# A change to a kernel

A Trainium2 kernel in raw Bass. Each change is traced through the code before it is run; then its result is given, and at the end why.

## The inputs

From the reference program:

~~~python
kernel_name = 'mk_adaln_ffn_d1_seqx_r8_1b8680'
~~~

The reference program's inputs, by name, type and shape:

~~~text
x: float32 [128, 32, 512]
itok_B_0_23: int32 [128]
L0_cond_W: float32 [512, 512]
L0_cond_b: float32 [512]
L0_cond_lora_As: float32 [32, 512, 16]
L0_cond_lora_Bs: float32 [32, 16, 512]
L0_ffn_qweight_gu: uint32 [64, 2752]
L0_ffn_qzeros_gu: uint32 [4, 344]
L0_ffn_scales_gu: float32 [4, 2752]
L0_ffn_g_idx_gu: int32 [512]
L0_ffn_qweight_down: uint32 [172, 512]
L0_ffn_qzeros_down: uint32 [10, 64]
L0_ffn_scales_down: float32 [10, 512]
L0_ffn_g_idx_down: int32 [1376]
~~~

## The kernel

This version passes the check below. Parts that the changes do not touch are left out, as marked.

~~~python
from contextlib import ExitStack
import concourse.bass as bass
from concourse import mybir
F32 = mybir.dt.float32
F32R = mybir.dt.float32r
BF16 = mybir.dt.bfloat16
I32 = mybir.dt.int32
U32 = mybir.dt.uint32
ALU = mybir.AluOpType
ACT = mybir.ActivationFunctionType
AX_X = mybir.AxisListType.X
P = 128
D = 512
KT = D // P
F = 1376
FT = -(-F // P)
BATCHES, T = 128, 32
SLOTS, R = 32, 16
TOKENS = BATCHES * T
TN = 512
NT = TOKENS // TN
TILE_BATCHES = TN // T
LB = P // R
LN = LB * T
LG = TN // LN
LORA_SCALE = 2.0
NIBBLES = 8
GU_GROUPS = D // P
D_GROUPS = F // P
BANKS = 4
HI, MID, LO = 0, 32, 64
PARTS = 96
Q_SLOTS = 3
# ... lines 34 to 41 stand in the diff
GATHER_AT = 4
GATHER_FIRST = 6
GATHER_SPLIT_AT = 6
LORA_AT = 9
def width(m):
    return min(P, F - m * P)
class BankOrder:
    def __init__(self):
        self.turn, self.fills, self.freed = 0, 0, [0] * BANKS
        self.parts = {}
    def add(self, part, names, repeats=1):
        assert repeats == 1 or len(names) % BANKS == 0
        places, uses, fills = {}, [0] * BANKS, 0
        for n, name in enumerate(names):
            bank = (self.turn + n) % BANKS
            if name is not None:
                fills += 1
                places[name] = (bank, self.fills + fills, self.freed[bank] + uses[bank])
                uses[bank] += 1
        self.parts[part] = (places, fills, uses)
        self.turn += len(names) * repeats
        self.fills += fills * repeats
        self.freed = [a + b * repeats for a, b in zip(self.freed, uses)]
    def bank(self, part, name):
        return self.parts[part][0][name][0]
    def filled(self, part, name, turn=0):
        places, fills, _ = self.parts[part]
        return turn * fills + places[name][1]
    def free(self, part, name, turn=0):
        places, _, uses = self.parts[part]
        bank, _, before = places[name]
        return turn * uses[bank] + before
    def taken(self, part, name, turn=0):
        return self.free(part, name, turn) + 1
def prologue_products():
    zero = [("zero", m, half) for m in range(FT) for half in range(2)]
    return zero[:2 * EARLY] + [("ranks",)] + zero[2 * EARLY:]
def tile_products(grouped, part):
    names = []
    for m in range(FT):
        if part == "first":
# ... lines 83 to 95 stand in the diff
    if not grouped:
        order.add("weights", [(what, m, half) for m in range(FT) for half in range(2)
                              for what in ("zero", "scale")])
    order.add("first", tile_products(grouped, "first"))
    order.add("loop", tile_products(grouped, "loop"), NT - 2)
# ... lines 101 to 107 stand in the diff
        def sem(name):
            return ctx.enter_context(nc.semaphore(name))
        gu_w = sb("gu_w", [P, FT, 2, KT, P], F32R)
        d_hi = sb("d_hi", [P, FT, D], F32R)
        d_lo = sb("d_lo", [P, FT, D], F32R)
# ... lines 113 to 117 left out
        res = sb("res", [P, KT, TN])
# ... lines 119 to 127 left out
        ranks = sb("ranks", [P, TN])
        ranks_hi = sb("ranks_hi", [P, TN], F32R)
        ranks_lo = sb("ranks_lo", [P, TN], F32R)
        acc = sb("acc", [P, 2, 2, TN])
        h_hi = sb("h_hi", [P, 2, TN], F32R)
        h_lo = sb("h_lo", [P, 2, TN], F32R)
        q_d_sb = sb("q_d_sb", [P, D_SLOTS, D], U32)
# ... lines 135 to 161 stand in the diff
        q_buffers = [buffer.rearrange("p a n -> p (a n)").bitcast(U32)
                     for buffer in (q_gu_sb, w_new, acc[:, 0], q_d_sb)]
# ... lines 164 to 167 left out
        qz_d_loaded = sem("qz_d_loaded")
        s_d_loaded = sem("s_d_loaded")
        columns_loaded = sem("columns_loaded")
# ... lines 171 to 173 left out
        a_loaded = sem("a_loaded")
        b_loaded = sem("b_loaded")
# ... lines 176 to 181 stand in the diff
        indices_made = sem("indices_made")
        constants_made = sem("constants_made")
# ... lines 184 to 186 left out
        member_gu_made = sem("member_gu_made")
        member_d_made = sem("member_d_made")
        form_known = sem("form_known")
# ... lines 190 to 196 left out
        d_hi_made = sem("d_hi_made")
# ... lines 198 to 200 left out
        res_made = sem("res_made")
# ... lines 202 to 212 left out
        h_lo_made = sem("h_lo_made")
        h_used = sem("h_used")
        down_filled = sem("down_filled")
# ... lines 216 to 221 stand in the diff
            odd = engine.value_load(odd_rows_i[0:1, 0:1], min_val=0, max_val=D)
            with engine.If(odd < 1):
# ... lines 224 to 242 left out
        def split_of(part, m):
            n, step = KT // SPLIT_STEPS, m - SPLIT_AT
# ... lines 245 to 255 left out
        def make_member(engine, settle, columns, groups, made):
            idx, wrap = gidx_float[:, columns], member[:, columns]
            settle(engine.tensor_copy(idx, gidx_sb[:, columns]))
            settle(engine.tensor_scalar(wrap, idx, 0.0, float(groups), ALU.is_lt, ALU.mult))
            settle(engine.tensor_tensor(idx, idx, wrap, ALU.add))
            settle(engine.tensor_scalar(idx, idx, 0.0, float(groups - 1), ALU.max, ALU.min))
            engine.tensor_scalar(member[:, columns], idx, group[0:PARTS, 0:1], None,
                                 ALU.is_equal).then_inc(made, 1)
# ... lines 264 to 271 left out
        def _(sp):
# ... lines 273 to 288 left out
            def load_q_down(grouped, order, m):
# ... lines 290 to 293 left out
                rows = width(m) // NIBBLES
                src = q_d[m * P // NIBBLES:m * P // NIBBLES + rows, :]
                sp.dma_start(q_d_sb[0:width(m), m % D_SLOTS, :],
                             src.unsqueeze(1).to_broadcast([rows, NIBBLES, D])
                             ).then_inc(qd_loaded[m % D_SLOTS], 16)
            sp.dma_start(slots_sb[:], slots).then_inc(slots_loaded, 16)
            sp.dma_start(gidx_sb[:, 0:D], gidx_gu.to_broadcast([PARTS, D])).then_inc(gidx_gu_loaded, 16)
            for k in range(KT):
                sp.dma_start(x_in[:, k, :], xT[k * P:(k + 1) * P, 0:TN]).then_inc(x0_loaded[k], 16)
                sp.dma_start(wc_in[k], wcT[k * P:(k + 1) * P, :]).then_inc(wc_loaded[k], 16)
# ... lines 304 to 310 stand in the diff
            for m, between in enumerate((3, 1, 6, 3, 2, 1)):
                for _ in range(between):
                    b = next(batches)
# ... lines 314 to 324 stand in the diff
                b = TILE_BATCHES - SP_B + m - EARLY
                if b < TILE_BATCHES:
                    gather_b(sp, b, slot_of(sp, 0, b))
                if m == EARLY:
                    for part in (HI, MID, LO):
                        sp.dma_start(scale_in[part:part + D_GROUPS, :], s_d).then_inc(s_d_loaded, 16)
# ... lines 331 to 340 stand in the diff
                            wait_taken(order, "prologue", ("zero", (FT - 1) // Q_SLOTS * Q_SLOTS, 1))
                        elif m >= 2:
                            wait_taken(order, "weights", ("zero", m - 2, 1))
                        load_q("weights", m)
                        for half in range(2):
# ... lines 346 to 348 left out
                            else:
                                sp.wait_ge(s_gu_made, i)
                            for part in (HI, MID, LO):
                                sp.dma_start(scale_in[part:part + GU_GROUPS, 0:width(m)],
                                             s_gu[:, columns_of(half, m)]).then_inc(s_gu_loaded, 16)
                            wait_taken(order, "weights", ("scale", m, half))
                            sp.dma_start(gu_w[:, m, half, :, 0:width(m)].bitcast(F32),
# ... lines 356 to 365 stand in the diff
                            load_q_down(grouped, order, m)
                            if m == 0:
                                sp.wait_ge(a_lo_made, LG)
                                sp.wait_ge(b_lo_made, 1)
# ... lines 370 to 373 left out
                    else:
                        if part == "loop":
                            sp.wait_ge(a_lo_made, LG * (t + 1))
                            sp.wait_ge(b_lo_made, t + 1)
                            gather(t + 1, range(GATHER_FIRST))
                        store(t - 1)
                        if part == "loop":
                            gather(t + 1, range(GATHER_FIRST, TILE_BATCHES))
                            load_x(t + 1)
# ... lines 383 to 396 stand in the diff
            pool.affine_select(out=mask[:], in_=mask[:], compare_op=ALU.is_ge, fill=0.0, base=0,
                               pattern=[[-R, LB], [0, T]], channel_multiplier=1).then_inc(mask_made, 1)
            pool.wait_ge(mask_made, 2)
            pool.affine_select(out=mask[:], in_=mask[:], compare_op=ALU.is_ge, fill=0.0, base=R - 1,
                               pattern=[[R, LB], [0, T]], channel_multiplier=-1).then_inc(mask_made, 1)
            steps = [0]
            def settle(instruction):
                steps[0] += 1
                instruction.then_inc(pool_step, 1)
# ... lines 406 to 412 stand in the diff
                    pool.tensor_tensor(by_rank(a_lo[:, g]), by_slot(g), by_rank(a_hi[:, g].bitcast(F32)),
                                       ALU.subtract).then_inc(a_lo_made, 1)
            def b_low(t):
                pool.wait_ge(adapters_hi_made, (LG + 1) * (t + 1))
                pool.tensor_tensor(b_lo[:], b_in[:], b_hi[:].bitcast(F32),
                                   ALU.subtract).then_inc(b_lo_made, 1)
            def ranks_low(t):
                pool.wait_ge(ranks_hi_made, t + 1)
                pool.tensor_tensor(ranks_lo[:], ranks[:], ranks_hi[:].bitcast(F32),
# ... lines 422 to 430 stand in the diff
                    pool.wait_ge(silu_made, FT * t + m + 1)
                    pool.wait_ge(taken[order.bank(part, name)], order.taken(part, name, turn))
                    pool.tensor_tensor(a[:, 1], a[:, 0], a[:, 1], ALU.mult).then_inc(h_made, 1)
                def h_low(t, m):
                    n = width(m)
# ... lines 436 to 449 stand in the diff
                            b_low(t + 1)
                        if grouped:
                            product(t, part, turn, m)
# ... lines 453 to 458 stand in the diff
        def _(act):
            def a_high(t):
                act.wait_ge(a_loaded, 16 * TILE_BATCHES * (t + 1))
                for g in range(LG):
                    act.activation(by_rank(a_hi[:, g]), by_slot(g), ACT.Copy).then_inc(adapters_hi_made, 1)
# ... lines 464 to 481 left out
            for n in range(NIBBLES):
                act.wait_ge(zero_unpacked, n + 1)
                act.activation(z_gu[:, n:2 * F:NIBBLES],
                               spare[n % 3].bitcast(U32)[0:GU_GROUPS, 0:2 * F // NIBBLES],
                               ACT.Copy, bias=1.0).then_inc(z_gu_made, 1)
            act.wait_ge(slots_loaded, 16)
            for b in range(TILE_BATCHES - SP_B):
                if b == LB:
                    a_high(0)
# ... lines 491 to 508 stand in the diff
                    elif part != "first":
                        act.wait_ge(h_lo_made, FT * t)
                def silu(t, part, turn, m):
                    a = acc[0:width(m), m % 2, 0]
# ... lines 513 to 521 left out
                def h_high(t, part, turn, m):
# ... lines 523 to 525 left out
                    else:
                        name = ("up", m, 0)
                        act.wait_ge(taken[order.bank(part, name)], order.taken(part, name, turn))
                    if m >= 2:
                        act.wait_ge(h_used, (FT - 1) * t + m - 1)
                    elif part != "first":
# ... lines 532 to 545 stand in the diff
                def tile(t, part, turn):
                    for m in range(FT):
                        acc_free(t, part, m)
# ... lines 549 to 560 stand in the diff
                            act.wait_ge(x_loaded, 16 * (t + 1))
                            act.activation(x_hi[:, k, :], x_in[:, k, :], ACT.Copy).then_inc(x_hi_made, 1)
                        if part != "last" and m == GATHER_SPLIT_AT:
                            a_high(t + 1)
                            b_high(t + 1)
                        silu(t, part, turn, m)
# ... lines 567 to 572 stand in the diff
                all_tiles(act, tile)
            in_both_forms(act, tiles)
        @block.vector
        def _(dve):
            steps = [0]
            def settle(instruction):
                steps[0] += 1
                instruction.then_inc(dve_step, 1)
                dve.wait_ge(dve_step, steps[0])
# ... lines 582 to 622 left out
            def cond_low(order, part, turn, t, j):
                bank = order.bank(part, ("cond", j))
                y_rest(t, j, ring[:, bank, :]).then_inc(taken[bank], 1)
            dve.wait_ge(indices_made, 1)
            settle(dve.tensor_scalar(column[:, 0:1], column[:, 0:1], 31, None, ALU.bitwise_and))
            dve.tensor_copy(group[:], column[:, 0:1])
            dve.tensor_scalar(shift[:], column[:, 1:2].bitcast(U32), 4 * (NIBBLES - 1), None,
                              ALU.bitwise_and).then_inc(constants_made, 1)
# ... lines 631 to 641 stand in the diff
                dve.wait_ge(wc_hi_made, k + 1)
                dve.tensor_tensor(wc_lo[:, k, :], wc_in[k], wc_hi[:, k, :].bitcast(F32),
                                  ALU.subtract).then_inc(wc_lo_made, 1)
# ... lines 645 to 651 left out
            dve.wait_ge(z_gu_made, NIBBLES)
            for m in range(EARLY):
                zero_weights(m)
# ... lines 655 to 667 stand in the diff
            dve.wait_ge(adapters_hi_made, LG + 1)
# ... lines 669 to 682 stand in the diff
                        n = width(m)
                        unpack_gate_up("weights", m)
                        for half in range(2):
# ... lines 686 to 691 left out
                            zero = order.bank("weights", ("zero", m, half))
# ... lines 693 to 696 left out
                            scale = order.bank("weights", ("scale", m, half))
# ... lines 698 to 701 left out
                def down_weights(m):
                    n = width(m)
                    zero, scale = [order.bank("first", (what, m)) for what in ("down zero", "down scale")]
                    q, w = q_d_sb[0:n, m % D_SLOTS], w_new[0:n, m % D_SLOTS]
                    dve.wait_ge(qd_loaded[m % D_SLOTS], 16 * (m // D_SLOTS + 1))
                    unpack(q)
                    if m >= D_SLOTS:
                        dve.wait_ge(d_lo_made, m - D_SLOTS + 1)
# ... lines 710 to 719 stand in the diff
                    a = acc[0:n, m % 2, half]
                    dve.wait_ge(taken[last], order.taken(part, (what, m, g - 1), turn))
                    dve.wait_ge(filled, order.filled(part, (what, m, g), turn))
                    dve.scalar_tensor_tensor(a, ring[0:n, bank, :], s_col[0:n, m, half, g:g + 1], a,
                                             ALU.mult, ALU.add).then_inc(taken[bank], 1)
                def product(part, turn, m):
                    n = width(m)
                    gate, up = [order.bank(part, (what, m, 0)) for what in ("gate", "up")]
                    dve.wait_ge(taken[gate], order.taken(part, ("gate", m, 0), turn))
                    dve.wait_ge(filled, order.filled(part, ("up", m, 0), turn))
# ... lines 730 to 738 stand in the diff
                    for m in range(FT):
                        if part == "first":
                            down_weights(m)
                        if grouped:
                            for g in range(1, GU_GROUPS):
# ... lines 744 to 750 stand in the diff
                            if part != "first" and m == 1:
# ... lines 752 to 756 left out
                        if part != "last" and m == LORA_AT:
                            take_ranks(order, part, turn, t + 1)
                    if part != "last":
# ... lines 760 to 766 stand in the diff
        @block.tensor
        def _(pe):
            def wait_free(order, part, name, turn=0):
                bank, before = order.bank(part, name), order.free(part, name, turn)
                if not (isinstance(before, int) and before == 0):
                    pe.wait_ge(taken[bank], before)
                return bank
# ... lines 774 to 777 left out
            def ranks_product(order, part, turn, t):
                bank = wait_free(order, part, ("ranks",), turn)
                pe.wait_ge(x_lo_made, KT * (t + 1))
                for g in range(LG):
                    pe.wait_ge(a_lo_made, LG * t + g + 1)
                    tokens = slice(g * LN, (g + 1) * LN)
# ... lines 784 to 787 left out
            def adapter_product(out, j):
                columns = slice(j * P, (j + 1) * P)
                for g in range(LG):
                    tokens = slice(g * LN, (g + 1) * LN)
                    split_product(out[:, tokens], b_hi[:, g, columns], b_lo[:, g, columns],
                                  ranks_hi[:, tokens], ranks_lo[:, tokens], False, False)
            def cond_product(order, part, turn, t, j):
                bank = wait_free(order, part, ("cond", j), turn)
                columns = slice(j * P, (j + 1) * P)
# ... lines 797 to 841 left out
            for m in range(LATE, FT):
# ... lines 843 to 849 stand in the diff
                        for half in range(2):
                            zero_product(order, "weights", m, half)
                            bank = wait_free(order, "weights", ("scale", m, half))
# ... lines 853 to 857 left out
                            mm.then_inc(filled, 1)
                    pe.wait_ge(w_moved, 16 * 2 * FT)
                def down_weight_products(m):
                    rows = slice(D + m * P, D + m * P + width(m))
                    bank = wait_free(order, "first", ("down zero", m))
# ... lines 863 to 874 stand in the diff
                    bank = wait_free(order, part, name, turn)
                    w = gu_w[:, m, half, g, 0:n]
                    pe.matmul(ring[0:n, bank, :], w, y_hi[:, g, :], start=True, stop=False)
                    pe.matmul(ring[0:n, bank, :], w, y_lo[:, g, :], start=False,
                              stop=True).then_inc(filled, 1)
                def general_product(part, turn, m, half):
                    name, n = (("gate", "up")[half], m, 0), width(m)
                    bank = wait_free(order, part, name, turn)
                    for k in range(KT):
                        w = gu_w[:, m, half, k, 0:n].bitcast(F32)
                        pe.matmul(ring[0:n, bank, :], w, y_hi[:, k, :].bitcast(F32),
                                  start=(k == 0), stop=False)
# ... lines 887 to 914 stand in the diff
                            down_weight_products(m)
                            if grouped:
                                for half in range(2):
                                    name = ("zero", m, half)
                                    pe.wait_ge(taken[order.bank("prologue", name)],
                                               order.taken("prologue", name))
                        if grouped:
# ... lines 922 to 932 stand in the diff
                        for j in range(KT):
                            cond_product(order, part, turn, t + 1, j)
                        if part == "first":
                            pe.wait_ge(d_lo_made, FT)
                        if not grouped:
                            for j in range(KT):
# ... lines 939 to 946 stand in the diff
    import numpy as np
# ... lines 948 to 953 left out
    arrays = {
# ... lines 955 to 966 left out
        "s_gu_col": s_gu[..., :full].reshape(GU_GROUPS, 2, FT - 1, P).transpose(3, 2, 1, 0),
        "s_gu_col_tail": s_gu[..., full:].transpose(2, 1, 0),
        "gidx_gu": a["L0_ffn_g_idx_gu"].reshape(1, D),
# ... lines 970 to 975 stand in the diff
    nc = bacc.Bacc("TRN2", target_bir_lowering=False, num_devices=1, dynamic_dma_scratch_size=1024)
    args = [nc.dram_tensor(name, v.shape, mybir.dt.from_np(v.dtype), kind="ExternalInput").ap()
            for name, v in arrays.items()]
    out = nc.dram_tensor("outT", (D, TOKENS), F32, kind="ExternalOutput").ap()
    adaln_ffn(nc, *args, out)
    result = run_bass_kernel_spmd(nc, [arrays], core_ids=[0])
    outT = np.asarray(result.results[0]["outT"])
    return np.ascontiguousarray(outT.T).reshape(BATCHES, T, D)
~~~

## The check

Each version is built for the chip and then run in the instruction-level simulator with its race detector on. The run must end, and the outputs must be finite and agree with the reference within bounds. A version can fail by a data race, a semaphore race, a deadlock, NaN or inf, wrong values, a read of memory that it has not written, or a refusal by the build. The simulator fills memory that was never written with NaN and refuses most reads of bytes that still belong to an earlier tile.

## Change 1, to the kernel above

~~~diff
--- before.py
+++ after.py
@@ -34,8 +34,8 @@
 EARLY = 6
 SP_B = 4
 LATE = 10
-MEMBER_CUT = FT // 2 * P
 D_SLOTS = 2
+SCALED = 2
 RES_AT = 4
 SPLIT_AT = 7
 SPLIT_STEPS = 2
@@ -83,13 +83,24 @@
             names += [("down zero", m), ("down scale", m)]
         for g in range(GU_GROUPS if grouped else 1):
             names += [("gate", m, g), ("up", m, g)]
+            if grouped and g < SCALED and (part != "first" or m >= 2):
+                names.append(("down", m, g))
         if m == LORA_AT and part != "last":
             names.append(("ranks",))
     if part == "loop":
         names += [None] * (-len(names + KT * [None]) % BANKS)
     if part != "last":
         names += [("cond", j) for j in range(KT)]
+    elif grouped:
+        names += [("down", m, j) for m in (FT, FT + 1) for j in range(SCALED)]
     return names
+def h_tile_of(part, m):
+    return m - 2 if m >= 2 else FT - 1 - m
+def additions(t, part, m):
+    if m < 0:
+        return FT * t - 2 if part != "first" else 0
+    done = min(m + 1, 2) + max(m - 2, 0) + (m > RES_AT)
+    return FT * t - 2 + done if part != "first" else max(done - 2, 0)
 def bank_order(grouped):
     order = BankOrder()
     order.add("prologue", prologue_products())
@@ -101,7 +112,7 @@
     order.add("last", tile_products(grouped, "last"))
     return order
 def adaln_ffn(nc, xT, slots, wcT, bias, lora_a, lora_b, q_gu, q_gu_tail, qz_gu, s_gu, s_gu_col,
-              s_gu_col_tail, gidx_gu, q_d, qz_d, s_d, gidx_d, outT):
+              s_gu_col_tail, gidx_gu, q_d, qz_d, s_d, s_d_col, gidx_d, outT):
     with ExitStack() as ctx:
         def sb(name, shape, dt=F32):
             return ctx.enter_context(nc.sbuf_tensor(name, shape, dt))
@@ -135,27 +146,33 @@
         q_gu_sb = sb("q_gu_sb", [P, 2, KT * P], U32)
         w_new = sb("w_new", [P, D_SLOTS, D])
         member = sb("member", [PARTS, D + F], BF16)
-        z_gu = sb("z_gu", [GU_GROUPS, 2 * F], BF16)
+        scratch = sb("scratch", [P, F])
         z_d = sb("z_d", [D_GROUPS, D], BF16)
         s_d_parts = sb("s_d_parts", [PARTS, D], BF16)
         s_col = sb("s_col", [P, FT, 2, GU_GROUPS])
+        s_d_col_sb = sb("s_d_col_sb", [P, SCALED, D_GROUPS])
         bias_sb = sb("bias_sb", [P, KT])
         shift = sb("shift", [P, 1], U32)
         group = sb("group", [P, 1])
         slots_sb = sb("slots_sb", [1, BATCHES], I32)
-        qz_d_sb = sb("qz_d_sb", [D_GROUPS, D // NIBBLES], U32)
         odd_rows = sb("odd_rows", [1, 1])
         odd_rows_i = sb("odd_rows_i", [1, 1], I32)
         column = sb("column", [P, 2], I32)
         gidx_sb = res[:].rearrange("p k n -> p (k n)").bitcast(I32)[0:PARTS, 0:D + F]
         gidx_float = gidx_sb.bitcast(F32)
-        regular = w_new[0:1, 0, :].bitcast(I32)
         qz_gu_sb = ranks[0:GU_GROUPS, 0:2 * F // NIBBLES].bitcast(U32)
+        qz_d_sb = ranks[0:D_GROUPS, TN - 2 * D // NIBBLES:TN - D // NIBBLES].bitcast(U32)
+        extremes, due = [ranks[0:1, i:i + 2 * (GU_GROUPS + FT)].rearrange("o (a m) -> o a m", a=2)
+                         for i in (2 * F // NIBBLES, TN - 2 * (GU_GROUPS + FT))]
+        extremes_due = due.bitcast(I32)
         spare = [acc[:, i // 2, i % 2, :] for i in range(4)]
         z_d_tmp = spare[2].bitcast(U32)[0:D_GROUPS, :]
         scale_in = spare[3][0:PARTS, :]
         scale_rest = spare[2].bitcast(BF16)[0:PARTS, 0:D]
         s_gu_parts = spare[1].bitcast(BF16)[0:PARTS, 0:P]
+        z_gu = scratch[0:GU_GROUPS, :].bitcast(BF16)
+        unit = [scratch[:, j * TN:(j + 1) * TN] for j in range(SCALED)]
+        early_sum = [q_gu_sb[:, j, :].bitcast(F32) for j in range(SCALED)]
         ring = ctx.enter_context(nc.psum_tensor("ring", [P, BANKS, TN], F32))
         down_ps = ctx.enter_context(nc.psum_tensor("down_ps", [P, KT, TN], F32))
         wc_in = [(q_gu_sb, q_d_sb)[k // 2][:, k % 2, :].bitcast(F32) for k in range(KT)]
@@ -176,6 +193,7 @@
         q_loaded = [sem(f"q_loaded{i}") for i in range(Q_SLOTS + 1)]
         qd_loaded = [sem(f"qd_loaded{i}") for i in range(D_SLOTS)]
         s_gu_loaded = sem("s_gu_loaded")
+        added = [sem(f"added{j}") for j in range(SCALED)]
         w_moved = sem("w_moved")
         out_stored = sem("out_stored")
         scale_in_cleared = sem("scale_in_cleared")
@@ -216,6 +234,8 @@
         out_made = sem("out_made")
         filled = sem("filled")
         taken = [sem(f"taken{b}") for b in range(BANKS)]
+        SUMS = {True: range(SCALED, KT), False: range(KT)}
+        STORES = {True: KT - SCALED + 1, False: KT}
         orders = {form: bank_order(form) for form in (True, False)}
         def in_both_forms(engine, run):
             engine.wait_ge(form_known, 1)
@@ -304,7 +324,7 @@
                 if k == 0:
                     sp.dma_start(qz_gu_sb, qz_gu).then_inc(qz_gu_loaded, 16)
             sp.dma_start(gidx_sb[:, D:D + F], gidx_d.to_broadcast([PARTS, F])).then_inc(gidx_d_loaded, 16)
-            sp.dma_start(qz_d_sb[:], qz_d).then_inc(qz_d_loaded, 16)
+            sp.dma_start(qz_d_sb, qz_d).then_inc(qz_d_loaded, 16)
             sp.wait_ge(scale_in_cleared, 1)
             sp.wait_ge(slots_loaded, 16)
             batches = iter(range(TILE_BATCHES))
@@ -314,11 +334,9 @@
                     gather_a(sp, b, slot_of(sp, 0, b))
                 if m == 0:
                     sp.wait_ge(wc_lo_made, 2)
-                elif m == 1:
-                    sp.wait_ge(form_known, 1)
                 elif m == 2:
                     sp.wait_ge(z_gu_made, NIBBLES)
-                else:
+                elif m >= Q_SLOTS:
                     wait_taken(orders[True], "prologue", ("zero", m - Q_SLOTS, 1))
                 load_q("prologue", m)
             for m in range(EARLY, FT):
@@ -331,10 +349,11 @@
                     sp.dma_start(bias_sb[:], bias).then_inc(columns_loaded, 16)
                 wait_taken(orders[True], "prologue", ("zero", m - Q_SLOTS, 1))
                 load_q("prologue", m)
+            sp.dma_start(s_d_col_sb[:], s_d_col).then_inc(columns_loaded, 16)
             sp.dma_start(s_col[:, 0:FT - 1, :, :], s_gu_col).then_inc(columns_loaded, 16)
             sp.dma_start(s_col[0:width(FT - 1), FT - 1, :, :], s_gu_col_tail).then_inc(columns_loaded, 16)
             def tiles(grouped):
-                order = orders[grouped]
+                order, split_from = orders[grouped], SUMS[grouped][0] * P
                 if not grouped:
                     for m in range(FT):
                         if m == 0:
@@ -356,10 +375,15 @@
                                          w_new[:, 0, 0:KT * width(m)].rearrange(
                                              "p (k n) -> p k n", k=KT)).then_inc(w_moved, 16)
                 def store(t):
-                    for j in range(KT):
-                        sp.wait_ge(out_made, KT * t + j + 1)
-                        sp.dma_start(outT[j * P:(j + 1) * P, bass.ds(t * TN, TN)],
-                                     res[:, j, :]).then_inc(out_stored, 16)
+                    sums, tokens = SUMS[grouped], bass.ds(t * TN, TN)
+                    if grouped:
+                        for j in range(SCALED):
+                            sp.wait_ge(added[j], FT * (t + 1))
+                        sp.dma_start(outT[0:SCALED * P, tokens].rearrange("(k p) n -> p k n", p=P),
+                                     res[:, 0:SCALED, :]).then_inc(out_stored, 16)
+                    for i, j in enumerate(sums):
+                        sp.wait_ge(out_made, len(sums) * t + i + 1)
+                        sp.dma_start(outT[j * P:(j + 1) * P, tokens], res[:, j, :]).then_inc(out_stored, 16)
                 def tile(t, part, turn):
                     if part == "first":
                         for m in range(FT):
@@ -383,14 +407,18 @@
                     if part == "last":
                         store(t)
                 all_tiles(sp, tile)
-                sp.wait_ge(out_stored, 16 * KT * NT)
+                sp.wait_ge(out_stored, 16 * STORES[grouped] * NT)
             in_both_forms(sp, tiles)
         @block.gpsimd
         def _(pool):
             pool.memset(scale_in, 0.0).then_inc(scale_in_cleared, 1)
             pool.iota(column[:, 0:1], [[0, 1]], base=0, channel_multiplier=1)
             pool.iota(column[:, 1:2], [[0, 1]], base=0, channel_multiplier=4)
-            pool.iota(regular.rearrange("o (k p) -> o k p", p=P), [[1, KT], [0, P]], base=0,
+            pool.iota(extremes_due[:, :, 0:GU_GROUPS], [[0, 2], [1, GU_GROUPS]], base=0,
+                      channel_multiplier=0)
+            pool.iota(extremes_due[:, :, GU_GROUPS:GU_GROUPS + D_GROUPS], [[0, 2], [1, D_GROUPS]], base=0,
+                      channel_multiplier=0)
+            pool.iota(extremes_due[:, :, GU_GROUPS + D_GROUPS:], [[0, 2], [1, 1]], base=D_GROUPS - 1,
                       channel_multiplier=0).then_inc(indices_made, 1)
             pool.memset(mask[:], LORA_SCALE).then_inc(mask_made, 1)
             pool.wait_ge(mask_made, 1)
@@ -406,7 +434,7 @@
                 pool.wait_ge(pool_step, steps[0])
             pool.wait_ge(constants_made, 1)
             pool.wait_ge(gidx_d_loaded, 16)
-            make_member(pool, settle, slice(D, D + MEMBER_CUT), D_GROUPS, member_d_made)
+            make_member(pool, settle, slice(D, D + F), D_GROUPS, member_d_made)
             def a_low(t):
                 for g in range(LG):
                     pool.wait_ge(adapters_hi_made, (LG + 1) * t + g + 1)
@@ -422,9 +450,8 @@
                                    ALU.subtract).then_inc(ranks_lo_made, 1)
             a_low(0)
             ranks_low(0)
-            make_member(pool, settle, slice(D + MEMBER_CUT, D + F), D_GROUPS, member_d_made)
             def tiles(grouped):
-                order = orders[grouped]
+                order, split_from = orders[grouped], SUMS[grouped][0] * P
                 def product(t, part, turn, m):
                     a = acc[0:width(m), m % 2]
                     name = ("up", m, GU_GROUPS - 1)
@@ -436,14 +463,33 @@
                     pool.wait_ge(h_hi_made, FT * t + m + 1)
                     pool.tensor_tensor(h_lo[0:n, m % 2], acc[0:n, m % 2, 1], h_hi[0:n, m % 2].bitcast(F32),
                                        ALU.subtract).then_inc(h_lo_made, 1)
+                def add(t, part, turn, m, j):
+                    sum_so_far = early_sum[j] if 2 < m <= RES_AT else res[:, j, :]
+                    before = additions(t, part, m - 1) + (m == RES_AT + 1)
+                    if not (isinstance(before, int) and before == 0):
+                        pool.wait_ge(added[j], before)
+                    bank = order.bank(part, ("down", m, j))
+                    pool.wait_ge(taken[bank], order.taken(part, ("down", m, j), turn))
+                    pool.tensor_tensor(sum_so_far, sum_so_far, unit[j], ALU.add).then_inc(added[j], 1)
+                def add_early(t, part, j):
+                    pool.wait_ge(added[j], additions(t, part, RES_AT))
+                    pool.wait_ge(res_made, t + 1)
+                    pool.tensor_tensor(res[:, j, :], res[:, j, :], early_sum[j],
+                                       ALU.add).then_inc(added[j], 1)
                 def tile(t, part, turn):
                     for m in range(FT):
                         if m >= 1:
                             h_low(t, m - 1)
+                        if grouped and m != 2 and (part != "first" or m > 2):
+                            for j in range(SCALED):
+                                if m == RES_AT + 1:
+                                    add_early(t, part, j)
+                                add(t, part, turn, m, j)
                         if part == "first":
                             n = width(m)
                             pool.wait_ge(d_hi_made, m + 1)
-                            pool.tensor_tensor(d_lo[0:n, m], w_new[0:n, m % D_SLOTS], d_hi[0:n, m].bitcast(F32),
+                            pool.tensor_tensor(d_lo[0:n, m, split_from:], w_new[0:n, m % D_SLOTS, split_from:],
+                                               d_hi[0:n, m, split_from:].bitcast(F32),
                                                ALU.subtract).then_inc(d_lo_made, 1)
                         if part != "last" and m == GATHER_SPLIT_AT:
                             a_low(t + 1)
@@ -453,6 +499,10 @@
                         if part != "last" and m == LORA_AT:
                             ranks_low(t + 1)
                     h_low(t, FT - 1)
+                    if grouped and part == "last":
+                        for m in (FT, FT + 1):
+                            for j in range(SCALED):
+                                add(t, part, turn, m, j)
                 all_tiles(pool, tile)
             in_both_forms(pool, tiles)
         @block.scalar
@@ -491,18 +541,27 @@
                 gather_b(act, b, slot_of(act, 0, b))
             b_high(0)
             ranks_high(orders[True], "prologue", 0, 0)
-            act.wait_ge(columns_loaded, 48)
+            act.wait_ge(columns_loaded, 64)
             for j in range(KT):
                 act.wait_ge(cond0_filled, j + 1)
                 round_y(j, down_ps[:, j, :])
             def tiles(grouped):
-                order = orders[grouped]
+                order, split_from = orders[grouped], SUMS[grouped][0] * P
                 def start_group(t, part, turn, m, half):
                     name = (("gate", "up")[half], m, 0)
                     bank, n = order.bank(part, name), width(m)
                     act.wait_ge(filled, order.filled(part, name, turn))
                     act.activation(acc[0:n, m % 2, half], ring[0:n, bank, :], ACT.Copy,
                                    scale=s_col[0:n, m, half, 0:1]).then_inc(taken[bank], 1)
+                def take_unit(t, part, turn, m, j):
+                    name, h_tile = ("down", m, j), h_tile_of(part, m)
+                    bank, group = order.bank(part, name), min(h_tile, D_GROUPS - 1)
+                    free = additions(t, part, -1 if m == 2 else m - 1)
+                    if not (isinstance(free, int) and free == 0):
+                        act.wait_ge(added[j], free)
+                    act.wait_ge(filled, order.filled(part, name, turn))
+                    act.activation(early_sum[j] if m == 2 else unit[j], ring[:, bank, :], ACT.Copy,
+                                   scale=s_d_col_sb[:, j, group:group + 1]).then_inc(taken[bank], 1)
                 def acc_free(t, part, m):
                     if m >= 2:
                         act.wait_ge(h_lo_made, FT * t + m - 1)
@@ -532,14 +591,14 @@
                         if m == 0:
                             act.wait_ge(h_used, (FT - 1) * t)
                         else:
-                            act.wait_ge(down_filled, KT * t)
+                            act.wait_ge(down_filled, len(SUMS[grouped]) * t)
                     act.activation(h_hi[0:n, m % 2], acc[0:n, m % 2, 1], ACT.Copy).then_inc(h_hi_made, 1)
                 def copy_residual(t, part):
                     act.wait_ge(x_lo_made, KT * (t + 1))
                     if part == "first":
-                        act.wait_ge(member_d_made, 2)
+                        act.wait_ge(form_known, 1)
                     else:
-                        act.wait_ge(out_stored, 16 * KT * t)
+                        act.wait_ge(out_stored, 16 * STORES[grouped] * t)
                     for k in range(KT):
                         c = act.activation(res[:, k, :], x_in[:, k, :], ACT.Copy)
                     c.then_inc(res_made, 1)
@@ -549,12 +608,18 @@
                         if grouped:
                             for half in range(2):
                                 start_group(t, part, turn, m, half)
+                            if part != "first" or m >= 2:
+                                take_unit(t, part, turn, m, 0)
                         if m >= 1:
                             h_high(t, part, turn, m - 1)
+                        if grouped and (part != "first" or m >= 2):
+                            for j in range(1, SCALED):
+                                take_unit(t, part, turn, m, j)
                         if part == "first":
                             n, name = width(m), ("down scale", m)
                             act.wait_ge(taken[order.bank(part, name)], order.taken(part, name))
-                            act.activation(d_hi[0:n, m], w_new[0:n, m % D_SLOTS], ACT.Copy).then_inc(d_hi_made, 1)
+                            act.activation(d_hi[0:n, m, split_from:], w_new[0:n, m % D_SLOTS, split_from:],
+                                           ACT.Copy).then_inc(d_hi_made, 1)
                         if m == RES_AT:
                             copy_residual(t, part)
                         for k in split_of(part, m):
@@ -567,6 +632,10 @@
                         if part != "last" and m == LORA_AT:
                             ranks_high(order, part, turn, t + 1)
                     h_high(t, part, turn, FT - 1)
+                    if grouped and part == "last":
+                        for m in (FT, FT + 1):
+                            for j in range(SCALED):
+                                take_unit(t, part, turn, m, j)
                     if part != "last":
                         for j in range(KT):
                             cond_high(order, part, turn, j)
@@ -631,11 +700,6 @@
             dve.wait_ge(constants_made, 1)
             dve.wait_ge(gidx_gu_loaded, 16)
             make_member(dve, settle, slice(0, D), GU_GROUPS, member_gu_made)
-            dve.wait_ge(member_gu_made, 1)
-            odd = gidx_float[0:1, 0:D]
-            settle(dve.tensor_tensor(odd, odd, regular, ALU.not_equal))
-            settle(dve.reduce_sum(odd_rows[:], odd, axis=AX_X))
-            dve.tensor_copy(odd_rows_i[:], odd_rows[:]).then_inc(form_known, 1)
             for k in range(KT):
                 dve.wait_ge(x_hi_made, k + 1)
                 x_low(k)
@@ -655,13 +719,26 @@
             dve.wait_ge(qz_d_loaded, 16)
             z_columns = z_d_tmp.rearrange("g (c n) -> g c n", n=NIBBLES)
             for n in range(NIBBLES):
-                z = dve.tensor_scalar(z_columns[:, :, n], qz_d_sb[:], 4 * n, 15, ALU.logical_shift_right,
+                z = dve.tensor_scalar(z_columns[:, :, n], qz_d_sb, 4 * n, 15, ALU.logical_shift_right,
                                       ALU.bitwise_and)
             settle(z)
             dve.tensor_scalar(z_d[:], z_d_tmp, 1.0, None, ALU.add).then_inc(z_d_made, 1)
             dve.wait_ge(z_d_made, 1)
             dve.wait_ge(s_d_loaded, 48)
             split_scale(s_d_parts[:], s_d_made)
+            dve.wait_ge(member_gu_made, 1)
+            dve.wait_ge(member_d_made, 1)
+            for i, extreme in enumerate((ALU.max, ALU.min)):
+                place = 0
+                for start, tiles_of, rows in ((0, KT, P), (D, FT - 1, P), (D + (FT - 1) * P, 1, width(FT - 1))):
+                    e = dve.tensor_reduce(extremes[:, i, place:place + tiles_of],
+                                          gidx_float[0:1, start:start + tiles_of * rows].rearrange(
+                                              "o (m p) -> o m p", p=rows), AX_X, extreme)
+                    place += tiles_of
+            settle(e)
+            settle(dve.tensor_tensor(extremes, extremes, extremes_due, ALU.not_equal))
+            settle(dve.reduce_sum(odd_rows[:], extremes.rearrange("o a m -> o (a m)"), axis=AX_X))
+            dve.tensor_copy(odd_rows_i[:], odd_rows[:]).then_inc(form_known, 1)
             dve.wait_ge(mask_made, 3)
             take_ranks(orders[True], "prologue", 0, 0)
             zero_weights(EARLY)
@@ -669,14 +746,14 @@
             dve.tensor_tensor(b_lo[:], b_in[:], b_hi[:].bitcast(F32), ALU.subtract).then_inc(b_lo_made, 1)
             for m in range(EARLY + 1, LATE):
                 zero_weights(m)
-            dve.wait_ge(columns_loaded, 48)
+            dve.wait_ge(columns_loaded, 64)
             for j in range(KT):
                 y_rest(0, j, down_ps[:, j, :]).then_inc(y0_made, 1)
             for m in range(LATE, FT):
                 zero_weights(m)
             before_forms = steps[0]
             def tiles(grouped):
-                order = orders[grouped]
+                order, split_from = orders[grouped], SUMS[grouped][0] * P
                 steps[0] = before_forms
                 if not grouped:
                     for m in range(FT):
@@ -710,10 +787,16 @@
                     elif m == 0 and not grouped:
                         dve.wait_ge(w_moved, 16 * 2 * FT)
                     dve.wait_ge(filled, order.filled("first", ("down zero", m)))
-                    dve.tensor_tensor(w, q, ring[0:n, zero, :], ALU.subtract).then_inc(taken[zero], 1)
+                    if grouped:
+                        dve.tensor_tensor(d_hi[0:n, m, 0:split_from], q[:, 0:split_from],
+                                          ring[0:n, zero, 0:split_from], ALU.subtract)
+                    w, q = w[:, split_from:], q[:, split_from:]
+                    dve.tensor_tensor(w, q, ring[0:n, zero, split_from:],
+                                      ALU.subtract).then_inc(taken[zero], 1)
                     dve.wait_ge(taken[zero], order.taken("first", ("down zero", m)))
                     dve.wait_ge(filled, order.filled("first", ("down scale", m)))
-                    dve.tensor_tensor(w, w, ring[0:n, scale, :], ALU.mult).then_inc(taken[scale], 1)
+                    dve.tensor_tensor(w, w, ring[0:n, scale, split_from:],
+                                      ALU.mult).then_inc(taken[scale], 1)
                 def add_group(part, turn, m, half, g):
                     what, n = ("gate", "up")[half], width(m)
                     bank, last = order.bank(part, (what, m, g)), order.bank(part, (what, m, g - 1))
@@ -730,9 +813,10 @@
                     dve.tensor_tensor(acc[0:n, m % 2, 1], acc[0:n, m % 2, 0], ring[0:n, up, :],
                                       ALU.mult).then_inc(taken[up], 1)
                 def output(t, j):
-                    if j == 0:
+                    sums = SUMS[grouped]
+                    if j == sums[0]:
                         dve.wait_ge(res_made, t + 1)
-                    dve.wait_ge(down_filled, KT * t + j + 1)
+                    dve.wait_ge(down_filled, len(sums) * t + j - sums[0] + 1)
                     dve.tensor_tensor(res[:, j, :], res[:, j, :], down_ps[:, j, :],
                                       ALU.add).then_inc(out_made, 1)
                 def tile(t, part, turn):
@@ -744,7 +828,7 @@
                                 for half in range(2):
                                     add_group(part, turn, m, half, g)
                                 j = (m - 1) * (GU_GROUPS - 1) + g - 1
-                                if part != "first" and m >= 1 and j < KT:
+                                if part != "first" and m >= 1 and j in SUMS[True]:
                                     output(t - 1, j)
                         else:
                             product(part, turn, m)
@@ -760,7 +844,7 @@
                         for j in range(KT):
                             cond_low(order, part, turn, t + 1, j)
                     else:
-                        for j in range(KT):
+                        for j in SUMS[grouped]:
                             output(t, j)
                 all_tiles(dve, tile)
             in_both_forms(dve, tiles)
@@ -843,7 +927,7 @@
                 for half in range(2):
                     zero_product(orders[True], "prologue", m, half)
             def tiles(grouped):
-                order = orders[grouped]
+                order, split_from = orders[grouped], SUMS[grouped][0] * P
                 pe.wait_ge(y0_made, KT)
                 if not grouped:
                     for m in range(FT):
@@ -863,12 +947,10 @@
                     if m == 0:
                         pe.wait_ge(member_d_made, 1)
                         pe.wait_ge(s_d_made, 1)
-                    elif m * P == MEMBER_CUT:
-                        pe.wait_ge(member_d_made, 2)
                     pe.matmul(ring[0:width(m), bank, :], member[0:D_GROUPS, rows], z_d[:],
                               start=True, stop=True).then_inc(filled, 1)
                     bank = wait_free(order, "first", ("down scale", m))
-                    pe.matmul(ring[0:width(m), bank, :], member[:, rows], s_d_parts[:],
+                    pe.matmul(ring[0:width(m), bank, split_from:], member[:, rows], s_d_parts[:, split_from:],
                               start=True, stop=True).then_inc(filled, 1)
                 def group_product(part, turn, m, half, g):
                     name, n = (("gate", "up")[half], m, g), width(m)
@@ -887,28 +969,31 @@
                         mm = pe.matmul(ring[0:n, bank, :], w, y_lo[:, k, :].bitcast(F32),
                                        start=False, stop=(k == KT - 1))
                     mm.then_inc(filled, 1)
-                def down_product(t, part, m, js):
-                    n = width(m)
-                    final = m == (FT - 1 if part == "last" else FT - 2)
+                def down_product(t, part, turn, step, js):
+                    m, sums = h_tile_of(part, step), SUMS[grouped]
+                    of_tile, n = (t if step >= 2 else t - 1), width(m)
+                    final = step == (FT + 1 if part == "last" else 1)
                     if js[0] == 0:
-                        pe.wait_ge(h_lo_made, FT * t + m + 1)
+                        pe.wait_ge(h_lo_made, FT * of_tile + m + 1)
                         if part == "first":
                             pe.wait_ge(d_lo_made, m + 1)
                     for j in js:
                         columns = slice(j * P, (j + 1) * P)
+                        if j not in sums:
+                            bank = wait_free(order, part, ("down", step, j), turn)
+                            w = d_hi[0:n, m, columns]
+                            pe.matmul(ring[:, bank, :], w, h_hi[0:n, m % 2], start=True, stop=False)
+                            pe.matmul(ring[:, bank, :], w, h_lo[0:n, m % 2], start=False,
+                                      stop=True).then_inc(filled, 1)
+                            continue
                         if m == 0 and part != "first":
-                            pe.wait_ge(out_made, KT * (t - 1) + j + 1)
+                            pe.wait_ge(out_made, len(sums) * (t - 1) + j - sums[0] + 1)
                         mm = split_product(down_ps[:, j, :], d_hi[0:n, m, columns], d_lo[0:n, m, columns],
                                            h_hi[0:n, m % 2], h_lo[0:n, m % 2], m == 0, final)
                         if final:
                             mm.then_inc(down_filled, 1)
                     if not final and js[-1] == KT - 1:
                         mm.then_inc(h_used, 1)
-                def down_products(t, part, m, js):
-                    if m >= 2:
-                        down_product(t, part, m - 2, js)
-                    elif part == "loop" or part == "last":
-                        down_product(t - 1, "loop", FT - 1 - m, js)
                 def tile(t, part, turn):
                     for m in range(FT):
                         if part == "first":
@@ -922,11 +1007,13 @@
                             for g in range(GU_GROUPS):
                                 for half in range(2):
                                     group_product(part, turn, m, half, g)
-                                down_products(t, part, m, [g])
+                                if part != "first" or m >= 2:
+                                    down_product(t, part, turn, m, [g])
                         else:
                             for half in range(2):
                                 general_product(part, turn, m, half)
-                            down_products(t, part, m, range(KT))
+                            if part != "first" or m >= 2:
+                                down_product(t, part, turn, m, range(KT))
                         if part != "last" and m == LORA_AT:
                             ranks_product(order, part, turn, t + 1)
                     if part != "last":
@@ -939,8 +1026,8 @@
                                 name = ("cond", j)
                                 pe.wait_ge(taken[order.bank(part, name)], order.taken(part, name, turn))
                     else:
-                        for m in (FT - 2, FT - 1):
-                            down_product(t, part, m, range(KT))
+                        for m in (FT, FT + 1):
+                            down_product(t, part, turn, m, range(KT))
                 all_tiles(pe, tile)
             in_both_forms(pe, tiles)
 def kernel(**inputs):
@@ -970,6 +1057,7 @@
         "q_d": a["L0_ffn_qweight_down"],
         "qz_d": a["L0_ffn_qzeros_down"],
         "s_d": a["L0_ffn_scales_down"],
+        "s_d_col": a["L0_ffn_scales_down"].reshape(D_GROUPS, KT, P)[:, :SCALED].transpose(2, 1, 0),
         "gidx_d": a["L0_ffn_g_idx_down"].reshape(1, F),
     }
     arrays = {name: np.ascontiguousarray(v) for name, v in arrays.items()}
~~~

### Trace

1. Hunks in order.
- Constants: MEMBER_CUT goes, SCALED=2 arrives. `tile_products` gains ("down", m, j) ring entries; `h_tile_of` and `additions` are new.
- SBUF: `scratch` (holds `z_gu` and `unit`), `s_d_col_sb`. `qz_d_sb`, `extremes` and `due` move into `ranks`; `early_sum` is in `q_gu_sb`.
- Semaphores `added[j]`; tables SUMS and STORES.
- SP: the form_known wait before q load 1 goes, an s_d_col load arrives, the store is merged for j=0,1.
- Pool: three iotas, one whole member build, `add`/`add_early`, d_lo on columns from split_from.
- ACT: columns_loaded 64, `take_unit`, new counts in h_high and copy_residual, d_hi partial.
- DVE: form test rebuilt and moved, `down_weights` and `output` reworked.
- PE: partial scale product, `down_product` by step.
- Host: s_d_col array.

2. Space. `z_gu` (5504 B) and `qz_d_sb` (256 B) leave; `scratch` takes 1376·4 = 5504 B and `s_d_col_sb` 80 B. The total shrinks. `z_gu` needs 2752 bf16, which is exactly 1376 fp32. Two units need 1024 of the 1376 columns.

3. Do the pieces in `ranks` overlap? qz_gu is 0:344, extremes 344:374, qz_d 384:448, due 482:512. They are disjoint. All DVE reads of qz_d, extremes and due are settled before `take_ranks(orders[True], "prologue", 0, 0)`, and that call is placed after the form test.

4. Form test. Places are 4 + 10 + 1 = 15 per extreme. Due holds 0..3, 0..9, then 9 for the tail, matching the clamp to groups-1. Does DVE read Pool's index columns too early? `dve.wait_ge(member_d_made, 1)` follows Pool's settled clamps. The int32 operand against fp32 is the same pairing as the removed `odd, regular` comparison, and the Trainium skill says integer operands are converted to fp32. The reduces run on DVE's strict FIFO and the last one is settled.

5. Removed waits. The form_known wait before q load 1 protected `regular` in w_new; that tensor is gone. `member_d_made` 2 becomes 1 with a single increment, PE still waits 1, and copy_residual now waits form_known, after the settled reductions that read res. No reader of gidx remains.

6. Could the later form_known make a cycle? DVE waits s_d_loaded (SP issues it at m=6, before waiting on zero 3, while DVE has done zeros 0..5) and member_d_made (Pool needs only constants_made and gidx_d_loaded). SP then waits zeros 3..7 up to load 10; DVE does zeros 6..9 before `columns_loaded` 64. Four DMAs give 64. No cycle.

7. Ring order. First: per m zero, scale, then gate, up, and for m≥2 down after g=0 and g=1. PE issues exactly that, `[g]` with g=0,1 being ring outputs. Loop length: 11·10 + 1 + 4 = 115, padded to 116 = 4·29, so `len(names) % BANKS == 0` holds. In the last part, steps 11 and 12 put j=0 and j=1 in the ring in PE's order, and ACT takes them in the same order.

8. Counts of `added[j]`. First: m=3 →1, m=4 →2, early merge →3, m=5 →4, through m=10 →9. Tile t=1: m=0 waits 11-2=9, m=1 waits 10, leaving 11. m=3 waits 11, m=4 waits 12; `add_early` waits additions(4) = 13, the next add waits 14, giving 15 = additions(5). After m=10 the count is 20 = 22-2. Last: steps 11, 12 end at 11(t+1), and the store waits `FT * (t + 1)`. Every wait matches.

9. Is a unit overwritten before Pool reads it? ACT step 4 of first waits additions(3)=1, step 5 waits 2, step 6 waits 4. In loop step 3 it waits 11t, which includes the m=1 add. Step 2 writes `early_sum` after 11t-2, past the previous tile's merge. Pool's m=3 read of early_sum follows the step 3 ACT increment on `taken`; ACT is strict FIFO, so step 2's write precedes it.

10. First write of early_sum against prologue use of q_gu_sb, and of unit against PE reading z_gu. Before step 0 ends PE has waited on all four banks for every prologue take, so DVE's zero reads of q are finished. The `filled` count needed by take_unit lies beyond all prologue zero products, so z_gu is no longer read.

11. Residual. ACT step 4 copies into res after `out_stored` 16·3·t. The store of tile t-1 waits the adds of steps 0 and 1 and outputs 2, 3. Pool's next res access waits `res_made`. Three DMA issues match STORES 3. In first, m=3 and 4 add into early_sum, so res is untouched before its copy.

12. Deadlock at a middle step m: PE down j=0 needs h_lo(m-2), made in Pool step m-1. ACT takes it, runs h_high(m-1) (product(m-1) precedes it on Pool), then takes j=1. PE's up(m,3) needs that bank, and nothing in h_high(m-1) depends on up(m,3). Pool does h_low(m-1), then the adds. h_high(1) waits `down_filled` 2t, from PE step 1's j=2,3. DVE down_weights(m) needs d_lo of m-2, which follows Pool's step m-2 adds. No loop closes.

13. Output accounting. DVE j=(m-1)·3+g-1 gives 2 at m=1,g=3 and 3 at m=2,g=1. PE at step 2 waits out_made 2(t-1)+1 before j=2 and 2(t-1)+2 before j=3; DVE reaches both without PE's later work. h_used still rises 10 per tile, on j=3.

14. Values and legality. For j<2, d_hi holds q minus zero, small integers, and the scale is applied per output column and group through `s_d_col_sb[:, j, group:group+1]`; the host transpose yields [P, 2, 10] with matching meaning. Unwritten d_lo columns 0:256 are never read in that form. DVE's d_hi write precedes its `taken[zero]` increment and reaches PE through ACT and `d_lo_made`. Pool adds only SBUF operands; ACT reads PSUM.

15. Do ACT and DVE incrementing one `taken[bank]` race? A bank is refilled only after `wait_free`, so increments on it are serial.

16. Some lines are left out (h_high's head, unpack, load_q). The printed lines show no fault. The riskiest access is Pool's `res[:, j, :]` update across the tile boundary, closed by `added[j]` into the store and `out_stored` into copy_residual. A pass is forecast, with remaining doubt in builder rules and unseen lines.

Verdict before the run: it passes the check (chance of passing: 80 in 100).

### Result

The version deadlocked.

~~~text
DeadlockException: Deadlock detected!
simulate(): machine quiescent with 40 timeline(s) still parked — deadlock:
  core 0 I-1039: parked on SemWait { wait: SyncWait { sync_type: semaphore, id: 164, ant_name: Some("out_made"), wait_mode: sem_ge_imm, wait_value: Some(13), wait_reg: None }, receive_overhead_ns: 0 }
  core 0 I-2322: parked on SemWait { wait: SyncWait { sync_type: semaphore, id: 160, ant_name: Some("h_hi_made"), wait_mode: sem_ge_imm, wait_value: Some(79), wait_reg: None }, receive_overhead_ns: 35 }
  core 0 I-3460: parked on SemWait { wait: SyncWait { sync_type: semaphore, id: 163, ant_name: Some("down_filled"), wait_mode: sem_ge_imm, wait_value: Some(14), wait_reg: None }, receive_overhead_ns: 8 }
  core 0 I-5051: parked on SemWait { wait: SyncWait { sync_type: semaphore, id: 163, ant_name: Some("down_filled"), wait_mode: sem_ge_imm, wait_value: Some(13), wait_reg: None }, receive_overhead_ns: 7 }
  core 0 I-7563: parked on SemWait { wait: SyncWait { sync_type: semaphore, id: 169, ant_name: Some("taken3"), wait_mode: sem_ge_imm, wait_value: Some(213), wait_reg: None }, receive_overhead_ns: 29 }
[cut]
~~~

## Trying a fix

The printed part of the message (the rest is cut) stops in the last tile, t = 7. DVE waits for `down_filled` 13 = 2·6+1 in `output(6, 2)`, and ACT for 14 = 2·7 in `h_high`. SP's `out_made` 13 and Pool's `h_hi_made` 79 = 77+2 follow from those; PE's `taken3` 213 is a ring bank that the stalled readers likely hold. With six tiles finished, the count stands at 12. In `down_product`, `final = step == (FT + 1 if part == "last" else 1)` makes step 1 of "last" non-final, although that step closes tile 6. It increments `h_used` instead. The removed call passed "loop" for those steps. The repair must make both step 1 and step `FT + 1` final; "first" never calls step 1 and only "last" reaches `FT + 1`.

~~~diff
--- before.py
+++ after.py
@@ -973,5 +973,5 @@
                     m, sums = h_tile_of(part, step), SUMS[grouped]
                     of_tile, n = (t if step >= 2 else t - 1), width(m)
-                    final = step == (FT + 1 if part == "last" else 1)
+                    final = step in (1, FT + 1)
                     if js[0] == 0:
                         pe.wait_ge(h_lo_made, FT * of_tile + m + 1)
~~~

Step 1 of tile 7 now raises `down_filled` from 12 to 14, which releases DVE and ACT, and step 12 brings it to 16 for the closing outputs. `h_used` stays at ten per tile, so its waits keep their meaning. No space or ring position changes. Six tiles ran through the same pattern; the remaining risk is in steps 11 and 12, which run for the first time, and in the final values. Chance of passing: 91 in 100.

The patched version passed the check.

The run confirms that closing tile 6 at step 1 and tile 7 at step 12 lets every wait in the check end with correct values; the patched version was not run on a chip. The patch cures the fault and gives up no overlap and no part of the change. The counts in the message belong to the grouped form, so this run does not prove the same line for the general form.

## Why change 1 failed

The step that computes a tile's last outstanding product must raise the count that readers of its sum await, in whichever part that step runs. The rule comes from the code: `output` and `h_high` count `down_filled` by finished tiles.

Before the change, `down_product(t - 1, "loop", FT - 1 - m, js)` protected the carried-over steps, because it passed "loop" for them whichever part ran them, so `final` was true at m = FT - 2. The same program lacks those increments on a chip, so it would hang there (not run).

The trace in hindsight. Step 12 failed: "h_high(1) waits `down_filled` 2t, from PE step 1's j=2,3." It assumed that step 1 is final in every part and did not try the last part. Setting part="last" and step=1 in the printed `final = step == (FT + 1 if part == "last" else 1)` gives false.

Step 13 repeats the miss. "h_used still rises 10 per tile" is false for tile 6, to which step 1 of the last part adds a stray increment. Its claim that DVE reaches both outputs without PE's later work also fails there, since PE's step 1 does not supply the counts that the outputs need.

Step 7 examined the last part's steps 11 and 12 for ring order, and step 8 for `added` counts, but no step quoted `final`. Step 16's statement that the printed lines show no fault was therefore wrong. The recounted `added` values of step 8 and the loop length of 116 in step 7 hold.

To carry over. When a software-pipelined loop's carried-over work is re-keyed from tile to step, evaluate each "final" condition for the carried step in the first, loop and last parts. Then total its increments against every wait.
